# Comparison constants moved into a PSUM bank, with the transpose and output banks merged and placing built in one instruction per part

A Trainium2 kernel in raw Bass, reviewed for correctness before it was run.

## The reference

~~~python
import numpy as np
import jax
import jax.numpy as jnp
def _softmax(x, axis=-1):
    return jax.nn.softmax(x, axis=axis)
def _gelu(x):
    return jax.nn.gelu(x, approximate=True)
def _silu(x):
    return jax.nn.silu(x)
def _sigmoid(x):
    return jax.nn.sigmoid(x)
def _layernorm(x, axis=-1, eps=1e-05):
    m = jnp.mean(x, axis=axis, keepdims=True)
    v = jnp.var(x, axis=axis, keepdims=True)
    return (x - m) / jnp.sqrt(v + eps)
def _scatter_add(tgt, idx, src, axis=0):
    return tgt.at[idx].add(src)
def _segment_sum(src, seg, n):
    return jax.ops.segment_sum(src, seg, n)
kernel_name = 'mk_gnn_preln_d1_gnn_r8_08bc4e'
def setup_inputs(seed: int=0):
    np.random.seed(seed)
    _w = jnp.asarray
    def _rec_inputs():
        import jax
        import jax.numpy as jnp
        _gk = jax.random.key(seed)
        x = -0.0003713 + 1 * jax.random.normal(jax.random.fold_in(_gk, 1), (12500, 128), jnp.float32)
        _s = jax.random.randint(jax.random.fold_in(_gk, 2), (200000,), 0, 12500, jnp.int32)
        _d = jax.random.randint(jax.random.fold_in(_gk, 3), (200000,), 0, 12500, jnp.int32)
        _loop = jnp.arange(12500, dtype=jnp.int32)
        src = jnp.concatenate([_s, _d, _loop])
        dst = jnp.concatenate([_d, _s, _loop])
        _o = jnp.argsort(dst, stable=True)
        src = src[_o]
        dst = dst[_o]
        edge_attr_48 = -4.21973e-05 + 0.999841 * jax.random.normal(jax.random.fold_in(_gk, 12), (412500, 48), jnp.float32)
        return (x, src, dst, edge_attr_48)
    x, src, dst, edge_attr_48 = _rec_inputs()
    def _L0_gnn_setup():
        import jax, jax.numpy as jnp
        import numpy as np
        N_NODES = 12500
        N_EDGES = 200000
        NODE_DIM = 128
        EDGE_DIM = 48
        GLOBAL_DIM = 64
        N_GRAPHS = 64
        HIDDEN = 256
        key = jax.random.key(seed)
        ks = jax.random.split(key, 9)
        nodes = jax.random.normal(ks[0], (N_NODES, NODE_DIM), dtype=jnp.float32)
        edges = jax.random.normal(ks[1], (N_EDGES, EDGE_DIM), dtype=jnp.float32)
        edge_index = jax.random.randint(ks[2], (2, N_EDGES), 0, N_NODES, dtype=jnp.int64)
        batch = jnp.sort(jax.random.randint(ks[3], (N_NODES,), 0, N_GRAPHS, dtype=jnp.int64))
        graph_globals = jax.random.normal(ks[4], (N_GRAPHS, GLOBAL_DIM), dtype=jnp.float32)
        in_dim = NODE_DIM + EDGE_DIM + GLOBAL_DIM
        s1 = 1.0 / np.sqrt(in_dim)
        s2 = 1.0 / np.sqrt(HIDDEN)
        W1 = jax.random.uniform(ks[5], (in_dim, HIDDEN), minval=-s1, maxval=s1, dtype=jnp.float32)
        b1 = jax.random.uniform(ks[6], (HIDDEN,), minval=-s1, maxval=s1, dtype=jnp.float32)
        W2 = jax.random.uniform(ks[7], (HIDDEN, NODE_DIM), minval=-s2, maxval=s2, dtype=jnp.float32)
        b2 = jax.random.uniform(ks[8], (NODE_DIM,), minval=-s2, maxval=s2, dtype=jnp.float32)
        return {'nodes': nodes, 'edges': edges, 'edge_index': edge_index, 'batch': batch, 'graph_globals': graph_globals, 'W1': W1, 'b1': b1, 'W2': W2, 'b2': b2}
    _L0_gnn_all = _L0_gnn_setup()
    _L0_gnn_in = {k: v for k, v in _L0_gnn_all.items() if k in ('graph_globals', 'W1', 'b1', 'W2', 'b2')}
    del _L0_gnn_all
    return {'x': x, 'src': src, 'dst': dst, 'edge_attr_48': edge_attr_48, 'L0_gnn_graph_globals': _L0_gnn_in['graph_globals'], 'L0_gnn_W1': _L0_gnn_in['W1'], 'L0_gnn_b1': _L0_gnn_in['b1'], 'L0_gnn_W2': _L0_gnn_in['W2'], 'L0_gnn_b2': _L0_gnn_in['b2']}
def reference(x, src, dst, edge_attr_48, L0_gnn_graph_globals, L0_gnn_W1, L0_gnn_b1, L0_gnn_W2, L0_gnn_b2):
    import jax
    import jax.numpy as jnp
    def _L0_gnn_ref(nodes, edges, edge_index, batch, graph_globals, W1, b1, W2, b2):
        import jax, jax.numpy as jnp
        import numpy as np
        N_NODES = 12500
        N_EDGES = 200000
        NODE_DIM = 128
        EDGE_DIM = 48
        GLOBAL_DIM = 64
        N_GRAPHS = 64
        HIDDEN = 256
        recv = edge_index[1]
        agg = jax.ops.segment_sum(edges, recv, num_segments=N_NODES)
        u = graph_globals[batch]
        x = jnp.concatenate([nodes, agg, u], axis=1)
        h = jax.nn.relu(x @ W1 + b1)
        return h @ W2 + b2
    edge_index = jnp.stack([src, dst])
    batch0 = jnp.zeros((12500,), jnp.int32)
    h = jnp.maximum(_layernorm(x, axis=-1), 0.0)
    x = x + _L0_gnn_ref(h, edge_attr_48, edge_index, batch0, L0_gnn_graph_globals, L0_gnn_W1, L0_gnn_b1, L0_gnn_W2, L0_gnn_b2)
    return x
_drawn_inputs = setup_inputs
def setup_inputs(seed=0):
    import zlib
    import numpy as np
    out = dict(_drawn_inputs(seed))
    spreads = {}
    factors = {'L0_gnn_b1': 4.149}
    for name, (base, spread) in spreads.items():
        noise = np.random.default_rng([zlib.crc32(name.encode()), seed]).standard_normal(out[name].shape)
        drawn = base * np.exp(spread * noise) if base else spread * noise
        out[name] = jnp.asarray(drawn.astype(out[name].dtype))
    for name, factor in factors.items():
        out[name] = (out[name] * factor).astype(out[name].dtype)
    return out
~~~

## The kernel before

This version passed the check below.

Parts that the change does not touch are left out, as marked.

~~~python
import concourse.bass as bass
from concourse import mybir
from contextlib import ExitStack
P = 128
EDGES_PER_ROW = 7
WINDOW = 32
F_NODE, F_EDGE, F_GLOBAL, HIDDEN = 128, 48, 64, 256
QUADS = ((0, 4), (4, 4), (8, 4), (12, 4), (16, 3))
QUAD_WINDOW = ((0, 124), (100, 236), (204, 348), (0, 124), (96, 212))
PART_QUADS = ((0, 1, 2), (3, 4))
PART_GROUP = (0, 12)
PART_WINDOW = (348, 212)
GROUPS = 19
NQ = len(QUADS)
LAST_QUADS = ((0, 4), (4, 1))
LAST_GROUPS = 5
TILE = 512
NJ = TILE // P
STACK, STACK_LOW = 112, 64
EPS = 1e-5
class At:
    def __init__(self, c, i=0):
        self.c, self.i = c, i
        self.static = isinstance(i, int)
        self.value = c + 2 * i if self.static else i * 2 + c
        self.parity = c % 2
        self.third = self.value % 3 if self.static else 0
        self.value_is_last = False
    def plus(self, n):
        return At(self.c + n, self.i)
    @property
    def turn(self):
        return self.i + self.c // 2
    def below(self, n):
        return self.static and self.value < n
class Again:
    def __init__(self, tiles, m):
        self.m, self.static, self.parity, self.third = m, False, 0, 0
        self.value = m + tiles
        self.value_is_last = isinstance(m, int)
    def below(self, n):
        return False
def gnn_kernel(nc, x, dst, edges, graph_globals, w1, b1, w2, b2, out):
    fp32, fp32r, i32 = mybir.dt.float32, mybir.dt.float32r, mybir.dt.int32
    ALU = mybir.AluOpType
    ACT = mybir.ActivationFunctionType
    AX = mybir.AxisListType
# ... lines 48 to 61 left out
    ROW = EDGES_PER_ROW * F_EDGE
    STEP_COLS = GROUPS * EDGES_PER_ROW
# ... lines 64 to 72 left out
    with ctx:
        def sb(name, shape, dt=fp32):
            return ctx.enter_context(nc.sbuf_tensor(name, shape, dt))
        def bank(name):
            return ctx.enter_context(nc.psum_tensor(name, [P, 512], fp32))
        def sem(name):
            return ctx.enter_context(nc.semaphore(name))
        edge_buf = [sb(f"edge_buf{p}", [P, GROUPS, ROW]) for p in range(2)]
        onehot = sb("onehot", [P, STEP_COLS, WINDOW])
        group_sums = [sb(f"group_sums{h}", [P, len(PART_QUADS[h]), F_EDGE]) for h in range(2)]
        placing = [sb(f"placing{h}", [P, len(PART_QUADS[h]), NJ, 36]) for h in range(2)]
        agg = sb("agg", [F_EDGE, NJ, strip])
        dst_rows = sb("dst_rows", [P, blocks, group_edges + 1], i32)
# ... lines 86 to 92 left out
        last_f = sb("last_f", [steps, GROUPS])
        first_rel = sb("first_rel", [steps, GROUPS + 1])
        last_rel = sb("last_rel", [steps, GROUPS])
        tests = sb("tests", [steps, 6, GROUPS])
        low_limit = sb("low_limit", [steps, GROUPS])
        high_limit = sb("high_limit", [steps, GROUPS])
        group_live = sb("group_live", [steps, GROUPS])
        final_node = sb("final_node", [steps, GROUPS])
        spread = sb("spread", [steps, NQ, 4, WINDOW])
        position = sb("position", [P, NQ * steps])
        step_base_i = sb("step_base_i", [1, n_bases], i32)
        step_base_f = sb("step_base_f", [1, n_bases])
        base_floor = sb("base_floor", [1, n_bases])
        step_base = sb("step_base", [1, n_bases], i32)
        step_base4 = sb("step_base4", [1, n_bases], i32)
        worst_all = sb("worst_all", [1, 1])
        violation = sb("violation", [P, blocks + 1])
        worst = sb("worst", [P, 1])
        general_flag = sb("general_flag", [1, 1], i32)
        ramp = sb("ramp", [P, WINDOW])
        node_ramp = sb("node_ramp", [P, NJ, P])
        ones = sb("ones", [P, P])
        ident = sb("ident", [P, P])
# ... lines 116 to 138 left out
        hidden = [sb(f"hidden{p}", [P, 2, TILE]) for p in range(2)]
        mlp_out = sb("mlp_out", [P, NJ, F_NODE])
        general_edges = edge_buf[1][:, 0, :]
        general_dst = edge_buf[1][:, 1, 0:STEP_COLS].bitcast(i32).rearrange("p (g r) -> p g r", r=EDGES_PER_ROW)
        general_rel = edge_buf[1][:, 2, 0:STEP_COLS]
        general_onehot = onehot[:, 0:EDGES_PER_ROW * TILE // WINDOW, :]\
            .rearrange("p (r c) w -> p r (c w)", r=EDGES_PER_ROW)
        group_bank = [bank(f"group_bank{h}") for h in range(2)]
        window_bank = [bank(f"window_bank{h}") for h in range(2)]
        turned_bank, out_bank = bank("turned_bank"), bank("out_bank")
        hidden_bank = [bank(f"hidden_bank{c}") for c in range(2)]
        dst_in = [sem(f"dst_in{b}") for b in range(blocks)]
        tables_in = [sem(f"tables_in{n}") for n in range(2)]
        bases_in = sem("bases_in")
        weights_in = sem("weights_in")
        edges_in = [[sem(f"edges_in{p}{q}") for q in range(NQ)] for p in range(2)]
        x_in = [sem(f"x_in{p}") for p in range(2)]
        stored = [sem(f"stored{p}") for p in range(2)]
        last_stored = sem("last_stored")
        consts_ready = sem("consts_ready")
        eps_ready = sem("eps_ready")
        ident_ready = sem("ident_ready")
        zeros_ready = sem("zeros_ready")
        ends_zeroed = sem("ends_zeroed")
        agg_zeroed = sem("agg_zeroed")
        rel_rows_ready = sem("rel_rows_ready")
        rel_turned = sem("rel_turned")
        rel_ready = sem("rel_ready")
        spread_ready = sem("spread_ready")
        position_turned = sem("position_turned")
        position_ready = sem("position_ready")
        bias_summed = sem("bias_summed")
        bias_ready = sem("bias_ready")
        setup_chain = sem("setup_chain")
        places_chain = sem("places_chain")
        base_ready = sem("base_ready")
        neg_first_ready = sem("neg_first_ready")
        setup_scalar = sem("setup_scalar")
        onehot_ready = sem("onehot_ready")
        edges_used = sem("edges_used")
        sums_copied = [sem(f"sums_copied{h}") for h in range(2)]
        placing_ready = [sem(f"placing_ready{h}") for h in range(2)]
        window_ready = [sem(f"window_ready{h}") for h in range(2)]
        agg_added = sem("agg_added")
# ... lines 183 to 188 left out
        x_turned = sem("x_turned")
        turned_copied = sem("turned_copied")
        hidden_ready = sem("hidden_ready")
        hidden_copied = sem("hidden_copied")
        out_ready = sem("out_ready")
        xb_ready = sem("xb_ready")
        out_copied = sem("out_copied")
        out_added = sem("out_added")
        last_added = sem("last_added")
# ... lines 198 to 213 left out
        def last_tile():
            k = At(tiles - 1)
            k.value_is_last = True
            return k
        def quads_of(s):
            return LAST_QUADS if s.static and s.value == steps - 1 else QUADS
        def part_quads(s, h):
            if s.static and s.value == steps - 1:
                return PART_QUADS[0][:len(LAST_QUADS)] if h == 0 else ()
# ... lines 223 to 253 left out
        def _(sp):
# ... lines 255 to 272 left out
            def load_quad(s, q):
                g0, ng = quads_of(s)[q]
                if not s.below(2):
                    sp.wait_ge(edges_used, s.plus(-2).value * NQ + q + 1)
                e0 = last_edge0 if s.static and s.value == steps - 1 else s.value * step_edges
                src = edge_view[bass.ds((e0 + g0 * group_edges) * F_EDGE, ng * group_edges * F_EDGE)]
# ... lines 279 to 349 left out
            with sp.If(flag > 0):
# ... lines 351 to 361 left out
                def tile(k):
                    load_x(k)
                    if k.value_is_last:
                        sp.wait_ge(out_added, k.value + 1)
                        store_last(k, stored[0])
                    else:
                        store(k)
                general_tiles(sp, tile)
                sp.wait_ge(stored[0], 16 * (tiles // 2 + tiles))
        @block.gpsimd
        def _(pool):
            chain = [0]
            def link(ins):
                chain[0] += 1
                ins.then_inc(places_chain, 1)
                pool.wait_ge(places_chain, chain[0])
            def places():
                pool.wait_ge(consts_ready, 2 * NQ + 8)
                link(pool.tensor_copy(first_rel[:, 0:GROUPS], low_limit[:, :]))
                pool.wait_ge(base_ready, 2)
                link(pool.tensor_copy(base_f[:, :], base_i[:, :]))
                for h, (g0, g1) in enumerate(((0, PART_GROUP[1]), (PART_GROUP[1], GROUPS))):
                    link(pool.tensor_scalar(first_rel[:, g0:g1], ends_i[:, g0:g1, 0], base_f[:, h:h + 1], None,
                                            ALU.subtract))
                padded = first_rel[:, :].unsqueeze(2).to_broadcast([steps, 4 * NQ, WINDOW])
                steps_ramp = ramp[0:steps, :].unsqueeze(1).to_broadcast([steps, 4 * NQ, WINDOW])
                pool.tensor_tensor(spread[:, :, :, :].rearrange("s q j w -> s (q j) w"), padded, steps_ramp,
                                   ALU.add).then_inc(spread_ready, 1)
            pool.memset(ones[:, :], 1.0).then_inc(ident_ready, 1)
            pool.wait_ge(ident_ready, 1)
            pool.affine_select(out=ident[:, :], in_=ones[:, :], compare_op=ALU.is_equal, fill=0.0,
                               base=0, pattern=[[-1, P]], channel_multiplier=1).then_inc(ident_ready, 1)
            pool.memset(ends_i[:, :, :], 0).then_inc(ends_zeroed, 1)
            pool.memset(eps_col[:, :], EPS).then_inc(eps_ready, 1)
            pool.iota(ramp[:, :], [[1, WINDOW]], base=0, channel_multiplier=0,
                      allow_small_or_imprecise_dtypes=True).then_inc(consts_ready, 1)
            pool.iota(node_ramp[:, :, :], [[1, NJ], [NJ, P]], base=0, channel_multiplier=0,
                      allow_small_or_imprecise_dtypes=True).then_inc(consts_ready, 1)
            pool.memset(first_rel[:, GROUPS:], 0.0).then_inc(consts_ready, 1)
            pool.iota(final_node[:, 0:PART_GROUP[1]], [[0, PART_GROUP[1]]], base=-TILE, channel_multiplier=TILE,
                      allow_small_or_imprecise_dtypes=True).then_inc(consts_ready, 1)
            pool.iota(final_node[:, PART_GROUP[1]:], [[0, GROUPS - PART_GROUP[1]]], base=0, channel_multiplier=TILE,
                      allow_small_or_imprecise_dtypes=True).then_inc(consts_ready, 1)
            pool.iota(base_floor[:, :].rearrange("o (s h) -> o s h", h=2), [[TILE, steps], [TILE, 2]], base=-TILE,
                      channel_multiplier=0, allow_small_or_imprecise_dtypes=True).then_inc(consts_ready, 1)
            pool.affine_select(out=group_live[:, :], in_=ones[0:steps, 0:GROUPS], compare_op=ALU.is_ge, fill=0.0,
                               base=n_groups - 1, pattern=[[-1, GROUPS]], channel_multiplier=-GROUPS)\
                .then_inc(consts_ready, 1)
            for (g0, ng), (low, high) in zip(QUADS, QUAD_WINDOW):
                pool.memset(low_limit[:, g0:g0 + ng], float(low)).then_inc(consts_ready, 1)
                pool.memset(high_limit[:, g0:g0 + ng], float(high - 1)).then_inc(consts_ready, 1)
            pool.memset(violation[:, :], 0.0).then_inc(consts_ready, 1)
            pool.dma_start(step_base_i[0:1, 0:2 * full_steps], bass.AP(
                tensor=dst.tensor, offset=0,
# ... lines 416 to 438 left out
            def add_out(k):
                pool.wait_ge(out_copied, k.value + 2)
                pool.wait_ge(xb_ready, k.value + 1)
                if isinstance(k, Again):
# ... lines 443 to 461 left out
        def _(act):
# ... lines 463 to 481 left out
            def copy_sums(s, h):
                quads = part_quads(s, h)
                act.wait_ge(edges_used, s.value * NQ + quads[-1] + 1)
                if s.value > 0:
                    act.wait_ge(window_ready[h], s.value)
# ... lines 487 to 490 left out
                for n0, n1, rows in pieces:
                    act.activation(group_sums[h][0:rows, n0:n1, :],
                                   group_bank[h][0:rows, n0 * F_EDGE:n1 * F_EDGE]
                                   .rearrange("p (q f) -> p q f", f=F_EDGE), ACT.Copy).then_inc(sums_copied[h], 1)
            def deviate(k):
                nj = strips_of(k)
# ... lines 497 to 507 left out
            def copy_turned(k):
# ... lines 509 to 514 left out
                act.activation(normed_t[k.parity][:, 0:cols], turned_bank[:, 0:cols], ACT.Copy)\
                   .then_inc(turned_copied, 1)
            def tile_high(k):
                if isinstance(k, Again):
                    act.wait_ge(general_added, 2 * tiles + 1)
                    act.wait_ge(hidden_ready, k.value * 2)
                else:
                    act.wait_ge(agg_added, min(2 * k.value + 3, all_adds))
                    if not k.below(2):
                        act.wait_ge(hidden_ready, 2 * k.value - 2)
                act.activation(sums_tile(k, 0), agg_tile(k), ACT.Copy).then_inc(tile_high_ready, 1)
            def relu_hidden(k):
                if isinstance(k, Again):
# ... lines 528 to 535 left out
            def copy_out(k):
# ... lines 537 to 540 left out
                act.activation(mlp_out[:, :, :].rearrange("p j f -> p (j f)")[:, 0:cols], out_bank[:, 0:cols],
                               ACT.Copy).then_inc(out_copied, 1)
            def load_ends(n):
                act.dma_start(ends_i[0:full_steps, :, n:n + 1], bass.AP(
# ... lines 545 to 555 left out
            def zero_strip(j):
                act.wait_ge(zeros_ready, 1)
                act.activation(agg[:, j, :], zeros[:, 0:1].to_broadcast([F_EDGE, strip]), ACT.Copy)\
                   .then_inc(agg_zeroed, 1)
            def split_weights():
                act.wait_ge(weights_in, 8 * 16)
                act.wait_ge(stacks_zeroed, 3)
                act.activation(w1_high[:, :], w1_edge[:, :], ACT.Copy).then_inc(w1_high_ready, 1)
            def bias():
                act.wait_ge(bias_summed, 1)
                for c in range(2):
                    act.activation(hidden_bias[:, c:c + 1], out_bank[:, c:c + 1], ACT.Identity,
                                   bias=b1_col[:, c:c + 1]).then_inc(bias_ready, 1)
                act.wait_ge(bias_ready, 2)
            act.sem_inc(hidden_copied, 2)
            act.sem_inc(out_copied, 1)
            zero_strip(2)
            copy_sums(At(0), 0)
            relative(1)
            act.wait_ge(position_turned, 1)
            act.activation(position[:, :], out_bank[:, 0:NQ * steps], ACT.Copy).then_inc(position_ready, 1)
            zero_strip(3)
            copy_sums(At(0), 1)
            copy_rel(1)
            relative(2)
            deviate(At(0))
            normalise(At(0))
            load_ends(1)
            copy_sums(At(1), 0)
            copy_rel(2)
# ... lines 586 to 629 left out
        def _(dve):
            chain = [0]
            def link(ins):
                chain[0] += 1
                ins.then_inc(setup_chain, 1)
                dve.wait_ge(setup_chain, chain[0])
            def first_relative():
                dve.wait_ge(dst_in[0], 16)
                dve.tensor_scalar(rel_rows[:, 0, :], dst_rows[:, 0, 0:group_edges], dst_rows[:, 0, 0:1], None,
                                  ALU.subtract).then_inc(rel_rows_ready, 1)
                r0, r1 = halves[1]
                dve.wait_ge(rel_turned, 2)
# ... lines 642 to 660 left out
            def check_windows():
# ... lines 662 to 664 left out
                for h, (g0, g1) in enumerate(((0, PART_GROUP[1]), (PART_GROUP[1], GROUPS))):
                    link(dve.tensor_scalar(last_rel[:, g0:g1], last_f[:, g0:g1], base_f[:, h:h + 1], None,
                                           ALU.subtract))
                link(dve.tensor_tensor(tests[:, 0, :], last_rel[:, :], first_rel[:, 0:GROUPS], ALU.subtract))
                link(dve.tensor_scalar(tests[:, 0, :], tests[:, 0, :], float(1 - WINDOW), None, ALU.add))
                link(dve.tensor_tensor(tests[:, 1, :], low_limit[:, :], first_rel[:, 0:GROUPS], ALU.subtract))
                link(dve.tensor_tensor(tests[:, 2, :], last_rel[:, :], high_limit[:, :], ALU.subtract))
                link(dve.tensor_tensor(tests[:, 3, :], final_node[:, :], first_f[:, :], ALU.subtract))
                link(dve.tensor_scalar(tests[:, 4, :], last_f[:, :], float(1 - nodes), None, ALU.add))
                link(dve.tensor_scalar(tests[:, 5, :], first_f[:, :], -1.0, None, ALU.mult))
                link(dve.tensor_tensor(tests[:, :, :], tests[:, :, :],
                                       group_live[:, :].unsqueeze(1).to_broadcast([steps, 6, GROUPS]), ALU.mult))
                link(dve.tensor_reduce(violation[0:steps, blocks:], tests[:, :, :].rearrange("s a g -> s (a g)"),
                                       AX.X, ALU.max))
                dve.tensor_reduce(worst[:, :], violation[:, :], AX.X, ALU.max).then_inc(worst_ready, 1)
            def make_onehot(s, q):
                if s.value >= steps or q >= len(quads_of(s)):
                    return
                g0, ng = quads_of(s)[q]
                if s.value > 0:
                    dve.wait_ge(edges_used, (s.value - 1) * NQ + q + 1)
                cols, c0 = ng * EDGES_PER_ROW, g0 * EDGES_PER_ROW
                r0 = s.value * STEP_COLS + c0
                dve.tensor_tensor(
                    onehot[:, c0:c0 + cols, :],
                    rel[:, r0:r0 + cols].unsqueeze(2).to_broadcast([P, cols, WINDOW]),
                    ramp[:, :].unsqueeze(1).to_broadcast([P, cols, WINDOW]),
                    ALU.is_equal).then_inc(onehot_ready, 1)
            def make_placing(s, h):
                if s.value == 0:
                    dve.wait_ge(position_ready, 1)
                else:
                    dve.wait_ge(window_ready[h], s.value)
                for n, q in enumerate(part_quads(s, h)):
                    low, high = QUAD_WINDOW[q]
                    rows = quads_of(s)[q][1] * WINDOW
                    dve.tensor_scalar(placing[h][0:rows, n, :, 0:(high - low) // NJ],
                                       node_ramp[0:rows, :, low // NJ:high // NJ],
                                       position[0:rows, q * steps + s.value:q * steps + s.value + 1], None,
                                       ALU.is_equal).then_inc(placing_ready[h], 1)
            def add_window(s, h):
                width = PART_WINDOW[h] // NJ
                n = 2 * s.value + h
                base = dve.value_load(step_base4[0:1, n:n + 1], min_val=0, max_val=(nodes - 1) // NJ)
                place = agg[:, :, bass.ds(base, width)]
                dve.wait_ge(window_ready[h], s.value + 1)
                if n > 0:
                    dve.wait_ge(agg_added, n)
                dve.tensor_tensor(place, place, window_bank[h][0:F_EDGE, :]
                                  .rearrange("f (j i) -> f j i", j=NJ)[:, :, 0:width], ALU.add)\
                    .then_inc(agg_added, 1)
            def moments(k):
                dve.wait_ge(*x_landed(k))
                if not k.below(1):
                    dve.wait_ge(shift_ready, k.value)
                for j in range(strips_of(k)):
                    dve.bn_stats(bn6[:, j, :], x_buf[k.parity][:, j, :]).then_inc(moments_halfway, 1)
            def join_moments(k):
                if k.static:
                    dve.wait_ge(moments_halfway, moments_before(k) + strips_of(k))
                for j in range(strips_of(k)):
                    dve.bn_aggr(mean_var[:, j, :], bn6[:, j, :]).then_inc(moments_ready, 1)
            def invert(k):
                dve.wait_ge(deviation_ready, k.value + 1)
                if not k.below(1):
                    dve.wait_ge(normed, k.value)
                nj = strips_of(k)
# ... lines 732 to 736 left out
            def tile_low(k):
                dve.wait_ge(tile_high_ready, k.value + 1)
                dve.tensor_tensor(sums_tile(k, STACK_LOW), agg_tile(k), sums_tile(k, 0).bitcast(fp32), ALU.subtract)\
                   .then_inc(tile_low_ready, 1)
            def last_out(k, bank, n):
                nj = strips_of(k)
                dve.wait_ge(out_ready, n)
                dve.wait_ge(xb_ready, n)
                dve.wait_ge(stored[k.parity], k.turn * 16)
                dve.tensor_tensor(out_buf[k.parity][:, 0:nj, :],
                                  bank[:, 0:nj * P].rearrange("p (j f) -> p j f", j=nj),
                                  xb_buf[k.third][:, 0:nj, :], ALU.add).then_inc(last_added, 1)
            first_relative()
            dve.wait_ge(consts_ready, 2 * NQ + 8)
            dve.wait_ge(rel_ready, 2)
            for q in PART_QUADS[0]:
                make_onehot(At(0), q)
            part_bases()
            for q in PART_QUADS[1]:
                make_onehot(At(0), q)
            for q in PART_QUADS[0]:
                make_onehot(At(1), q)
            step_bases()
            make_placing(At(0), 0)
            make_placing(At(0), 1)
            moments(At(0))
            join_moments(At(0))
            invert(At(0))
            for q in PART_QUADS[1]:
                make_onehot(At(1), q)
            dve.wait_ge(agg_zeroed, 4)
            for s in range(1, full_steps):
                n = At(s + 1)
# ... lines 770 to 785 left out
                if s == 1:
                    dve.wait_ge(w1_high_ready, 1)
                    dve.tensor_tensor(w1_low[:, :], w1_edge[:, :], w1_high[:, :].bitcast(fp32), ALU.subtract)\
                       .then_inc(w1_split, 1)
                if s == blocks:
                    dve.wait_ge(rel_ready, 2 * blocks)
                    c0 = first_last * EDGES_PER_ROW
                    link(dve.memset(rel[0:masked_rows, c0:c0 + EDGES_PER_ROW], -1.0))
                    link(dve.memset(rel[0:masked_rows + 1, c0:c0 + masked_rest], -1.0))
            second, last = At(tiles - 2), last_tile()
            add_window(At(full_steps - 1), 0)
            moments(last)
            make_placing(At(steps - 1), 0)
            tile_low(At(tiles - 3))
            join_moments(last)
            invert(last)
            add_window(At(full_steps - 1), 1)
            add_window(At(steps - 1), 0)
            tile_low(second)
            tile_low(last)
            for b in range(blocks):
                check_sorted(b)
            check_windows()
            last_out(second, out_bank, tiles - 1)
            last_out(last, turned_bank, tiles)
            dve.wait_ge(worst_shared, 1)
            dve.tensor_reduce(worst_all[0:1, :], group_bank[1][0:1, 0:P], AX.X, ALU.max).then_inc(setup_chain, 1)
            dve.wait_ge(setup_chain, chain[0] + 1)
            dve.tensor_scalar(general_flag[:, :], worst_all[0:1, :], 0.0, None, ALU.is_gt).then_inc(flag_ready, 1)
            dve.wait_ge(flag_ready, 1)
            flag = dve.value_load(general_flag[0:1, 0:1], min_val=0, max_val=1)
            with dve.If(flag > 0):
                dve.sem_inc(general_staged, 1)
                dve.sem_inc(general_added, 1)
                dve.wait_ge(stored[0], 16 * (tiles // 2))
                dve.wait_ge(stored[1], 16 * (tiles // 2) + 16)
                dve.wait_ge(last_stored, 16)
                dve.sem_inc(out_copied, 2)
                dve.sem_inc(out_added, 2)
                def chunk(b, n, group0, ng):
                    cols = ng * EDGES_PER_ROW
                    dve.wait_ge(general_dst_in, n * 16 + 16)
                    dve.wait_ge(general_staged, group0 * 2 + 1)
                    dve.tensor_copy(general_rel[:, 0:cols], general_dst[:, 0:ng, :].rearrange("p g r -> p (g r)"))\
                        .then_inc(general_rel_chain, 1)
                    dve.wait_ge(general_rel_chain, n * 3 + 1)
# ... lines 832 to 838 left out
                    with dve.Fori(0, ng) as g:
# ... lines 840 to 845 left out
                        dve.tensor_tensor(
# ... lines 847 to 850 left out
                            .to_broadcast([P, EDGES_PER_ROW, TILE]),
                            ALU.is_equal).then_inc(general_staged, 1)
                with dve.Fori(0, tiles) as b:
                    with dve.Fori(0, full_steps) as c:
# ... lines 855 to 872 left out
        def _(pe):
# ... lines 874 to 885 left out
            def sum_quad(s, q):
                g0, ng = quads_of(s)[q]
                h = 0 if q in PART_QUADS[0] else 1
                n = q - PART_QUADS[h][0]
                p = s.parity
                pe.wait_ge(edges_in[p][q], s.turn * 16 + 16)
                pe.wait_ge(onehot_ready, s.value * NQ + q + 1)
                if n == 0 and not s.below(1):
                    pe.wait_ge(sums_copied[h], s.value * (h + 1))
                for r in range(EDGES_PER_ROW):
                    for j in range(ng):
                        done = pe.matmul(
                            group_bank[h][WINDOW * j:WINDOW * (j + 1), n * F_EDGE:(n + 1) * F_EDGE],
                            onehot[:, (g0 + j) * EDGES_PER_ROW + r, :],
                            edge_buf[p][:, g0 + j, r * F_EDGE:(r + 1) * F_EDGE],
                            start=(r == 0), stop=(r == EDGES_PER_ROW - 1))
                done.then_inc(edges_used, 1)
            def sum_part(s, h, clock=0):
                for q in part_quads(s, h):
                    sum_quad(s, q)
                    keep_clock(clock, turned_bank)
            def place(s, h):
                quads = part_quads(s, h)
                last = s.static and s.value == steps - 1
                pe.wait_ge(sums_copied[h], s.value + 2 if last else s.plus(1).value * (h + 1))
                pe.wait_ge(placing_ready[h], s.value * len(PART_QUADS[h]) + len(quads))
                if not s.below(1):
                    pe.wait_ge(agg_added, s.value * 2 + h - 1)
                bank = window_bank[h][0:F_EDGE, :].rearrange("f (j i) -> f j i", j=NJ)
                for n, q in enumerate(quads):
                    low, high = QUAD_WINDOW[q]
                    rows = quads_of(s)[q][1] * WINDOW
                    done = pe.matmul(bank[:, :, low // NJ:high // NJ], group_sums[h][0:rows, n, :],
                                     placing[h][0:rows, n, :, 0:(high - low) // NJ],
                                     start=(n == 0), stop=(n == len(quads) - 1), skip_group_check=True)
                done.then_inc(window_ready[h], 1)
            def turn_x(k):
                pe.wait_ge(normed, k.value + 1)
                if not k.below(1):
                    pe.wait_ge(turned_copied, k.value)
                for j in range(strips_of(k)):
                    done = pe.transpose(turned_bank[:, j * P:(j + 1) * P], normed_x[:, j, :], ident[:, :])
                done.then_inc(x_turned, 1)
            def first_layer(k):
                pe.wait_ge(turned_copied, k.value + 1)
                cols = strips_of(k) * P
                for c in range(2):
                    pe.wait_ge(hidden_copied, k.value * 2 + c + 1)
                    pe.matmul(hidden_bank[c][:, 0:cols], w1_node[:, c * P:(c + 1) * P], normed_t[k.parity][:, 0:cols],
                              start=True, stop=False)
                    if c == 0:
                        pe.wait_ge(tile_low_ready, k.value + 1)
                    pe.matmul(hidden_bank[c][:, 0:cols], w1_high[:, c * P:(c + 1) * P], tile_sums[k.parity][:, 0:cols],
                              start=False, stop=False)
                    pe.matmul(hidden_bank[c][:, 0:cols], w1_low[:, c * P:(c + 1) * P], tile_sums[k.parity][:, 0:cols],
                              start=False, stop=True).then_inc(hidden_ready, 1)
            def second_layer(k, to_bank=out_bank):
                pe.wait_ge(hidden_copied, k.value * 2 + 4)
                if to_bank is out_bank:
                    pe.wait_ge(out_copied, k.value + 1)
                for j in range(strips_of(k)):
                    for c in range(2):
                        done = pe.matmul(to_bank[:, j * P:(j + 1) * P], hidden[k.parity][:, c, j * P:(j + 1) * P],
                                         w2_sb[:, c, :], start=(c == 0), stop=(c == 1))
                done.then_inc(out_ready, 1)
            def turn_places():
                pe.wait_ge(spread_ready, 1)
                for q in range(NQ):
                    done = pe.transpose(out_bank[:, q * steps:(q + 1) * steps],
                                        spread[:, q, :, :].rearrange("s j w -> s (j w)"), ident[0:steps, 0:steps])
                done.then_inc(position_turned, 1)
            def sum_bias():
                pe.wait_ge(position_ready, 1)
                pe.wait_ge(weights_in, 8 * 16)
                for c in range(2):
                    done = pe.matmul(out_bank[:, c:c + 1], w1_global[:, c * P:(c + 1) * P], global_col[:, :],
                                     start=True, stop=True)
                done.then_inc(bias_summed, 1)
            def keep_clock(n, bank):
                ones16 = ones[:, :].bitcast(mybir.dt.bfloat16)
                for _ in range(n):
                    pe.matmul(bank[:, 0:2 * P], ones16[:, 0:P], ones16[:, :], start=True, stop=True)
            def step(s):
                sum_part(s, 0)
                place(s.plus(-1), 1)
                turn_x(s.plus(-1))
                if not s.below(2):
                    first_layer(s.plus(-2))
                sum_part(s, 1)
                place(s, 0)
                if not s.below(2):
                    second_layer(s.plus(-2))
            def share_worst():
                pe.wait_ge(worst_ready, 1)
                pe.wait_ge(sums_copied[1], full_steps * 2)
                pe.transpose(group_bank[1][0:1, 0:P], worst[:, :], ident[:, :]).then_inc(worst_shared, 1)
            pe.wait_ge(ident_ready, 2)
            keep_clock(14, turned_bank)
            turn_rel(0)
            keep_clock(8, turned_bank)
            sum_part(At(0), 0, clock=2)
            sum_part(At(0), 1, clock=2)
            turn_places()
            turn_rel(1)
            sum_part(At(1), 0)
            place(At(0), 0)
            place(At(0), 1)
            turn_rel(2)
            turn_x(At(0))
            sum_part(At(1), 1)
            turn_rel(3)
            place(At(1), 0)
            sum_bias()
            pe.wait_ge(w1_split, 1)
            pe.wait_ge(rel_ready, 2 * blocks)
            with pe.Fori(1, full_steps // 2) as i:
                step(At(0, i))
                step(At(1, i))
            final, third, second, last = At(steps - 1), At(tiles - 3), At(tiles - 2), last_tile()
            place(At(full_steps - 1), 1)
            turn_x(second)
            sum_part(final, 0)
            first_layer(third)
            place(final, 0)
            turn_x(last)
            second_layer(third)
            first_layer(second)
            first_layer(last)
            second_layer(second)
            second_layer(last, turned_bank)
            share_worst()
            pe.wait_ge(flag_ready, 1)
            flag = pe.value_load(general_flag[0:1, 0:1], min_val=0, max_val=1)
            with pe.If(flag > 0):
                pe.wait_ge(zeros_ready, 1)
                pe.sem_inc(general_used, 1)
                bank_g = window_bank[0][0:F_EDGE, :]
                def chunk(group0, ng):
                    with pe.Fori(0, ng) as g:
# ... lines 1025 to 1043 left out
_INS = ["x", "dst", "edge_attr_48", "L0_gnn_graph_globals", "L0_gnn_W1", "L0_gnn_b1", "L0_gnn_W2", "L0_gnn_b2"]
def kernel(**inputs):
# ... lines 1046 to 1051 left out
    for name in _INS:
        a = _np.ascontiguousarray(inputs[name])
        arrays[f"in_{name}"] = a
        args.append(nc.dram_tensor(f"in_{name}", a.shape, _mybir.dt.from_np(a.dtype), kind="ExternalInput").ap())
    shape = arrays["in_x"].shape
    args.append(nc.dram_tensor("out_0", shape, _mybir.dt.from_np(_np.dtype("float32")), kind="ExternalOutput").ap())
# ... lines 1058 to 1060 left out
~~~

## The change

The two small tables that VectorE compares against, the 32-wide ramp and the per-step group positions, are to live in a PSUM bank, so that the one-hot and placing instructions take one operand from SBUF and one from PSUM. To free that bank, the transposed node tile and the second layer's output share `out_bank`, with new waits separating the two uses. Positions are stored relative to each quad's window start, so one `tensor_tensor` builds all placing matrices of a part. The last tile's output goes to `group_bank[0]`, and the clock-keeping matmuls go to `window_bank[0]`.

~~~diff
--- before.py
+++ after.py
@@ -9,8 +9,9 @@
 QUAD_WINDOW = ((0, 124), (100, 236), (204, 348), (0, 124), (96, 212))
 PART_QUADS = ((0, 1, 2), (3, 4))
 PART_GROUP = (0, 12)
 PART_WINDOW = (348, 212)
+PLACE_WIDTH = (36, 31)
 GROUPS = 19
 NQ = len(QUADS)
 LAST_QUADS = ((0, 4), (4, 1))
 LAST_GROUPS = 5
@@ -98,9 +99,9 @@
         high_limit = sb("high_limit", [steps, GROUPS])
         group_live = sb("group_live", [steps, GROUPS])
         final_node = sb("final_node", [steps, GROUPS])
         spread = sb("spread", [steps, NQ, 4, WINDOW])
-        position = sb("position", [P, NQ * steps])
+        place_rel = sb("place_rel", [steps, GROUPS + 1])
         step_base_i = sb("step_base_i", [1, n_bases], i32)
         step_base_f = sb("step_base_f", [1, n_bases])
         base_floor = sb("base_floor", [1, n_bases])
         step_base = sb("step_base", [1, n_bases], i32)
@@ -144,9 +145,13 @@
         general_onehot = onehot[:, 0:EDGES_PER_ROW * TILE // WINDOW, :]\
             .rearrange("p (r c) w -> p r (c w)", r=EDGES_PER_ROW)
         group_bank = [bank(f"group_bank{h}") for h in range(2)]
         window_bank = [bank(f"window_bank{h}") for h in range(2)]
-        turned_bank, out_bank = bank("turned_bank"), bank("out_bank")
+        out_bank = bank("out_bank")
+        turned_bank = out_bank
+        const_bank = bank("const_bank")
+        ramp_const = const_bank[:, 0:WINDOW]
+        position_const = const_bank[:, WINDOW:WINDOW + NQ * steps].rearrange("p (q s) -> p q s", s=steps)
         hidden_bank = [bank(f"hidden_bank{c}") for c in range(2)]
         dst_in = [sem(f"dst_in{b}") for b in range(blocks)]
         tables_in = [sem(f"tables_in{n}") for n in range(2)]
         bases_in = sem("bases_in")
@@ -166,8 +171,9 @@
         rel_ready = sem("rel_ready")
         spread_ready = sem("spread_ready")
         position_turned = sem("position_turned")
         position_ready = sem("position_ready")
+        ramp_ready = sem("ramp_ready")
         bias_summed = sem("bias_summed")
         bias_ready = sem("bias_ready")
         setup_chain = sem("setup_chain")
         places_chain = sem("places_chain")
@@ -382,9 +388,10 @@
                 link(pool.tensor_copy(base_f[:, :], base_i[:, :]))
                 for h, (g0, g1) in enumerate(((0, PART_GROUP[1]), (PART_GROUP[1], GROUPS))):
                     link(pool.tensor_scalar(first_rel[:, g0:g1], ends_i[:, g0:g1, 0], base_f[:, h:h + 1], None,
                                             ALU.subtract))
-                padded = first_rel[:, :].unsqueeze(2).to_broadcast([steps, 4 * NQ, WINDOW])
+                link(pool.tensor_tensor(place_rel[:, 0:GROUPS], first_rel[:, 0:GROUPS], low_limit[:, :], ALU.subtract))
+                padded = place_rel[:, :].unsqueeze(2).to_broadcast([steps, 4 * NQ, WINDOW])
                 steps_ramp = ramp[0:steps, :].unsqueeze(1).to_broadcast([steps, 4 * NQ, WINDOW])
                 pool.tensor_tensor(spread[:, :, :, :].rearrange("s q j w -> s (q j) w"), padded, steps_ramp,
                                    ALU.add).then_inc(spread_ready, 1)
             pool.memset(ones[:, :], 1.0).then_inc(ident_ready, 1)
@@ -396,9 +403,9 @@
             pool.iota(ramp[:, :], [[1, WINDOW]], base=0, channel_multiplier=0,
                       allow_small_or_imprecise_dtypes=True).then_inc(consts_ready, 1)
             pool.iota(node_ramp[:, :, :], [[1, NJ], [NJ, P]], base=0, channel_multiplier=0,
                       allow_small_or_imprecise_dtypes=True).then_inc(consts_ready, 1)
-            pool.memset(first_rel[:, GROUPS:], 0.0).then_inc(consts_ready, 1)
+            pool.memset(place_rel[:, GROUPS:], 0.0).then_inc(consts_ready, 1)
             pool.iota(final_node[:, 0:PART_GROUP[1]], [[0, PART_GROUP[1]]], base=-TILE, channel_multiplier=TILE,
                       allow_small_or_imprecise_dtypes=True).then_inc(consts_ready, 1)
             pool.iota(final_node[:, PART_GROUP[1]:], [[0, GROUPS - PART_GROUP[1]]], base=0, channel_multiplier=TILE,
                       allow_small_or_imprecise_dtypes=True).then_inc(consts_ready, 1)
@@ -571,10 +578,8 @@
             act.sem_inc(out_copied, 1)
             zero_strip(2)
             copy_sums(At(0), 0)
             relative(1)
-            act.wait_ge(position_turned, 1)
-            act.activation(position[:, :], out_bank[:, 0:NQ * steps], ACT.Copy).then_inc(position_ready, 1)
             zero_strip(3)
             copy_sums(At(0), 1)
             copy_rel(1)
             relative(2)
@@ -687,22 +692,21 @@
                 r0 = s.value * STEP_COLS + c0
                 dve.tensor_tensor(
                     onehot[:, c0:c0 + cols, :],
                     rel[:, r0:r0 + cols].unsqueeze(2).to_broadcast([P, cols, WINDOW]),
-                    ramp[:, :].unsqueeze(1).to_broadcast([P, cols, WINDOW]),
+                    ramp_const.unsqueeze(1).to_broadcast([P, cols, WINDOW]),
                     ALU.is_equal).then_inc(onehot_ready, 1)
             def make_placing(s, h):
                 if s.value == 0:
                     dve.wait_ge(position_ready, 1)
                 else:
                     dve.wait_ge(window_ready[h], s.value)
-                for n, q in enumerate(part_quads(s, h)):
-                    low, high = QUAD_WINDOW[q]
-                    rows = quads_of(s)[q][1] * WINDOW
-                    dve.tensor_scalar(placing[h][0:rows, n, :, 0:(high - low) // NJ],
-                                       node_ramp[0:rows, :, low // NJ:high // NJ],
-                                       position[0:rows, q * steps + s.value:q * steps + s.value + 1], None,
-                                       ALU.is_equal).then_inc(placing_ready[h], 1)
+                q0, nq, width = PART_QUADS[h][0], len(part_quads(s, h)), PLACE_WIDTH[h]
+                dve.tensor_tensor(placing[h][:, 0:nq, :, 0:width],
+                                  node_ramp[:, :, 0:width].unsqueeze(1).to_broadcast([P, nq, NJ, width]),
+                                  position_const[:, q0:q0 + nq, s.value:s.value + 1].unsqueeze(3)
+                                  .to_broadcast([P, nq, NJ, width]),
+                                  ALU.is_equal).then_inc(placing_ready[h], 1)
             def add_window(s, h):
                 width = PART_WINDOW[h] // NJ
                 n = 2 * s.value + h
                 base = dve.value_load(step_base4[0:1, n:n + 1], min_val=0, max_val=(nodes - 1) // NJ)
@@ -745,10 +749,12 @@
                 dve.wait_ge(stored[k.parity], k.turn * 16)
                 dve.tensor_tensor(out_buf[k.parity][:, 0:nj, :],
                                   bank[:, 0:nj * P].rearrange("p (j f) -> p j f", j=nj),
                                   xb_buf[k.third][:, 0:nj, :], ALU.add).then_inc(last_added, 1)
+            dve.wait_ge(consts_ready, 2 * NQ + 8)
+            dve.tensor_copy(ramp_const, ramp[:, :]).then_inc(ramp_ready, 1)
             first_relative()
-            dve.wait_ge(consts_ready, 2 * NQ + 8)
+            dve.wait_ge(ramp_ready, 1)
             dve.wait_ge(rel_ready, 2)
             for q in PART_QUADS[0]:
                 make_onehot(At(0), q)
             part_bases()
@@ -756,8 +762,11 @@
                 make_onehot(At(0), q)
             for q in PART_QUADS[0]:
                 make_onehot(At(1), q)
             step_bases()
+            dve.wait_ge(position_turned, 1)
+            dve.tensor_copy(position_const.rearrange("p q s -> p (q s)"), out_bank[:, 0:NQ * steps])\
+               .then_inc(position_ready, 1)
             make_placing(At(0), 0)
             make_placing(At(0), 1)
             moments(At(0))
             join_moments(At(0))
@@ -806,9 +815,9 @@
             for b in range(blocks):
                 check_sorted(b)
             check_windows()
             last_out(second, out_bank, tiles - 1)
-            last_out(last, turned_bank, tiles)
+            last_out(last, group_bank[0], tiles)
             dve.wait_ge(worst_shared, 1)
             dve.tensor_reduce(worst_all[0:1, :], group_bank[1][0:1, 0:P], AX.X, ALU.max).then_inc(setup_chain, 1)
             dve.wait_ge(setup_chain, chain[0] + 1)
             dve.tensor_scalar(general_flag[:, :], worst_all[0:1, :], 0.0, None, ALU.is_gt).then_inc(flag_ready, 1)
@@ -902,14 +911,14 @@
                 done.then_inc(edges_used, 1)
             def sum_part(s, h, clock=0):
                 for q in part_quads(s, h):
                     sum_quad(s, q)
-                    keep_clock(clock, turned_bank)
+                    keep_clock(clock, window_bank[0])
             def place(s, h):
                 quads = part_quads(s, h)
                 last = s.static and s.value == steps - 1
                 pe.wait_ge(sums_copied[h], s.value + 2 if last else s.plus(1).value * (h + 1))
-                pe.wait_ge(placing_ready[h], s.value * len(PART_QUADS[h]) + len(quads))
+                pe.wait_ge(placing_ready[h], s.value + 1)
                 if not s.below(1):
                     pe.wait_ge(agg_added, s.value * 2 + h - 1)
                 bank = window_bank[h][0:F_EDGE, :].rearrange("f (j i) -> f j i", j=NJ)
                 for n, q in enumerate(quads):
@@ -920,8 +929,14 @@
                                      start=(n == 0), stop=(n == len(quads) - 1), skip_group_check=True)
                 done.then_inc(window_ready[h], 1)
             def turn_x(k):
                 pe.wait_ge(normed, k.value + 1)
+                if isinstance(k, Again):
+                    pe.wait_ge(out_copied, k.value + 1)
+                elif not k.below(1):
+                    pe.wait_ge(out_copied, min(k.value, tiles - 2) if k.static else k.value)
+                else:
+                    pe.wait_ge(position_ready, 1)
                 if not k.below(1):
                     pe.wait_ge(turned_copied, k.value)
                 for j in range(strips_of(k)):
                     done = pe.transpose(turned_bank[:, j * P:(j + 1) * P], normed_x[:, j, :], ident[:, :])
@@ -942,8 +957,11 @@
             def second_layer(k, to_bank=out_bank):
                 pe.wait_ge(hidden_copied, k.value * 2 + 4)
                 if to_bank is out_bank:
                     pe.wait_ge(out_copied, k.value + 1)
+                    if not isinstance(k, Again):
+                        ahead = 3 if k.static and k.value == tiles - 3 else 2
+                        pe.wait_ge(turned_copied, k.plus(ahead).value)
                 for j in range(strips_of(k)):
                     for c in range(2):
                         done = pe.matmul(to_bank[:, j * P:(j + 1) * P], hidden[k.parity][:, c, j * P:(j + 1) * P],
                                          w2_sb[:, c, :], start=(c == 0), stop=(c == 1))
@@ -954,9 +972,9 @@
                     done = pe.transpose(out_bank[:, q * steps:(q + 1) * steps],
                                         spread[:, q, :, :].rearrange("s j w -> s (j w)"), ident[0:steps, 0:steps])
                 done.then_inc(position_turned, 1)
             def sum_bias():
-                pe.wait_ge(position_ready, 1)
+                pe.wait_ge(turned_copied, 1)
                 pe.wait_ge(weights_in, 8 * 16)
                 for c in range(2):
                     done = pe.matmul(out_bank[:, c:c + 1], w1_global[:, c * P:(c + 1) * P], global_col[:, :],
                                      start=True, stop=True)
@@ -979,11 +997,11 @@
                 pe.wait_ge(worst_ready, 1)
                 pe.wait_ge(sums_copied[1], full_steps * 2)
                 pe.transpose(group_bank[1][0:1, 0:P], worst[:, :], ident[:, :]).then_inc(worst_shared, 1)
             pe.wait_ge(ident_ready, 2)
-            keep_clock(14, turned_bank)
+            keep_clock(14, window_bank[0])
             turn_rel(0)
-            keep_clock(8, turned_bank)
+            keep_clock(8, window_bank[0])
             sum_part(At(0), 0, clock=2)
             sum_part(At(0), 1, clock=2)
             turn_places()
             turn_rel(1)
@@ -996,8 +1014,9 @@
             turn_rel(3)
             place(At(1), 0)
             sum_bias()
             pe.wait_ge(w1_split, 1)
+            pe.wait_ge(bias_ready, 2)
             pe.wait_ge(rel_ready, 2 * blocks)
             with pe.Fori(1, full_steps // 2) as i:
                 step(At(0, i))
                 step(At(1, i))
@@ -1011,9 +1030,9 @@
             second_layer(third)
             first_layer(second)
             first_layer(last)
             second_layer(second)
-            second_layer(last, turned_bank)
+            second_layer(last, group_bank[0])
             share_worst()
             pe.wait_ge(flag_ready, 1)
             flag = pe.value_load(general_flag[0:1, 0:1], min_val=0, max_val=1)
             with pe.If(flag > 0):
~~~

## The check

The check is the build for the chip, then a run in the instruction-level simulator with its race detector on. The run must end, and the outputs must be finite and agree with the reference within bounds. The ways it can end:

A. it passes
B. a data race: two accesses to the same memory (SBUF, PSUM or DRAM) that nothing orders, a PSUM bank conflict among them
C. a semaphore race: a wait that different increments can meet, or an increment or clear that is not ordered with a wait and can change what the wait sees
D. deadlock or hang: instructions wait on each other for ever, whether the build finds the cycle, the simulator stops, or the run times out
E. NaN or inf turns up in an output or on the way
F. wrong values: finite, but they differ from the reference by more than the check allows
G. a read of memory that was never written or still holds another tile's data, or an access out of bounds
H. the build refuses the kernel: no space, an operand or instruction that the hardware rules do not allow, or a check of the builder such as low-precision accumulation
I. the chip stops the program with an error

## The review, before the run

The sizes are 12500 nodes and 412500 edges. That gives 461 groups, `full_steps` = 24, `steps` = 25, `tiles` = 25 and `blocks` = 4.

**Bank budget.** Two group, two window, `out_bank`, `const_bank` and two hidden banks make eight. `const_bank` uses 32 + 125 = 157 of 512 columns. Only VectorE touches it.

**Shared `out_bank`, steady state.** PE writes in the order `turn_x(s-1)`, `second_layer(s-2)`, `turn_x(s)`.
- `out_copied` starts at 1, so the copy of tile k-2 brings it to k. `turn_x(k)` waits for exactly k, and also for `turned_copied >= k`.
- `second_layer(k)` follows `turn_x(k+1)` and waits for `turned_copied >= k+2` and `out_copied >= k+1`. Both readers are covered.

**Shared `out_bank`, tail.**
- `turn_x(23)` and `turn_x(24)` both follow `second_layer(21)`. The wait `min(k.value, tiles - 2)` = 23 is the copy of tile 21.
- `second_layer(22)` follows `turn_x(24)` and waits for 22+3 = 25. `second_layer(23)` also waits for 25.
- ACT copies tiles 0..22, so `out_copied` reaches 24, which is what `second_layer(23)` needs.

**Shared `out_bank`, prologue.**
- The transposed positions are read by VectorE. `turn_x(At(0))` waits on `position_ready`.
- `sum_bias` waits for `turned_copied >= 1`. The first loop `turn_x` comes after `pe.wait_ge(bias_ready, 2)`.

**Fallback path.** After `dve.sem_inc(out_copied, 2)` the count is 26. `turn_x(Again)` waits for m+26.

**Last tile in `group_bank[0]`.** `place(final, 0)` waits for `sums_copied[0]` >= 26, both pieces of the final copy. That precedes `second_layer(last, group_bank[0])` on PE. VectorE reads after `out_ready >= 25`, and `share_worst` writes the other group bank.

**`keep_clock` into `window_bank[0]`.** It runs only before the first `place`. The first placing matmul has `start=True`. The Trainium skill's PSUM page says this clears the written bits of the whole bank over the quadrants written, so later quads overwrite or add as in any other step. `turn_rel` is not shown. The old order keeps it out of `turned_bank`, the window banks and `out_bank`, so it likely uses the hidden banks: `keep_clock`, `place` and `sum_bias` follow it with no wait on its copies.

**Placing.**
- `node_ramp` holds j + 4i. Window starts 0, 100, 204, 0, 96 are multiples of 4, so subtracting `low_limit` preserves each match.
- Needed widths are 31, 34, 36 and 31, 29. `PLACE_WIDTH` (36, 31) covers them.
- Extra rows for the three-group quad and the final step are defined but unread. Column `GROUPS` of `place_rel` is zeroed.
- One increment per step matches `s.value + 1`, ending at 25 and 24.
- `check_windows` still reads the unshifted `first_rel`.

**Operand rules.** Each `tensor_tensor` takes one PSUM input, within the skill's limit. The placing instruction has three free dimensions, and the skill's DVE operands page describes this layout as three 3-D patterns. PSUM writes are fp32.

**Start-up waits.** Pool raises `consts_ready` 18 times = 2·5+8, before it waits on another engine. The VectorE work that `position_turned` depends on, the bases and the step-0 one-hots among it, is all issued earlier. ACT loses its wait on `position_turned`. `load_ends(1)` stays ordered behind Pool's table reads, because `normalise(At(0))` needs `invert(At(0))`, which VectorE issues after its own wait.

**Least trusted place.** ACT's unchanged order is partly out of sight. The merged bank needs at least three things of it:
- `copy_out(k-2)` must come before `copy_turned(k)`.
- `copy_turned(At(0))` must come before `bias()`, and `bias()` before step 2.
- `copy_turned(last)` must come before `copy_out` of tile 22.

Any other order is a deadlock. The visible prologue follows PE order, ending at `copy_rel(2)`, just before the point for `copy_turned(At(0))`. `split_weights` must already precede step 2 because of `w1_split`. The special cases `ahead = 3` and `tiles - 2` follow the tail order exactly. Following PE order satisfies all three.

Chances: A 0.76, B 0.05, C 0.02, D 0.09, E 0.01, F 0.02, G 0.01, H 0.03, I 0.01.

Forecast: A

## The result

The version passed the check. It also gave the right result on a Trainium2 chip.

## An earlier try

An earlier version of this change failed with a data race:

~~~text
PsumBankConflict: PSUM bank conflict (core 0): PE WRITE(out_bank) and the earlier Activation READ(out_bank) both use PSUM bank 4, partitions 0-31, and nothing orders them: the earlier instruction is Activation instruction #40 and engine PE is only synchronized with Activation instructions through #38. Two engines may not access one 2048-byte PSUM bank within the same 32-partition quadrant at the same time, reads included and whether or not their bytes overlap (here partitions 0-127 on Activation and 0-127 on PE): the bank is one single-ported RAM per partition and the hardware does not arbitrate. On trn2 the NEFF runs to completion and NRT reports TRAINIUM_NC_ERROR_TYPE_PSUM_COLLISION (NRT_EXEC_COMPLETED_WITH_ERR, code 1004), a colliding read can return corrupted data and a colliding Activation or DVE write is mostly dropped; measured for every pairing of a PE write, an Activation read or write and a DVE read or write in one block, clean across quadrants and across banks. Order the two with a semaphore wait, or put them on different banks. (neuron-cc's scheduler fences such pairs, in a pass concourse does not run; Tile serializes the accesses to each PSUM bank.)
[cut]
~~~

From that version to this one:

~~~diff
--- before.py
+++ after.py
@@ -1009,18 +1009,19 @@
             place(At(0), 0)
             place(At(0), 1)
             turn_rel(2)
             turn_x(At(0))
             sum_part(At(1), 1)
             turn_rel(3)
             place(At(1), 0)
             sum_bias()
             pe.wait_ge(w1_split, 1)
+            pe.wait_ge(bias_ready, 2)
             pe.wait_ge(rel_ready, 2 * blocks)
             with pe.Fori(1, full_steps // 2) as i:
                 step(At(0, i))
                 step(At(1, i))
             final, third, second, last = At(steps - 1), At(tiles - 3), At(tiles - 2), last_tile()
             place(At(full_steps - 1), 1)
             turn_x(second)
             sum_part(final, 0)
             first_layer(third)
~~~

## Which parts matter

Each of these was run through the same check:

- the change without its part at lines 911 to 946 (from `pe.wait_ge(placing_ready[h], s.value * len(PART_QUADS[h]) + len(quads)`) of the kernel before: deadlocked ("DeadlockException: Deadlock detected! / simulate(): machine quiescent with 20 timeline(s) still parked — deadlock: /   core 0 I-100: parked on SemWait { wait: SyncWait { sync_type: semaphore, id: 144, ant_name: Some("edges_used"), wait_mode: sem_ge_imm, wait_value: Some(9), wait_reg: None }, receive_overhead_ns: 0 }")

## Why

The sizes behind the counts are 25 tiles, 25 steps and 24 full steps. Banks are few, so most of the risk is in `out_bank`, which `turned_bank = out_bank` now makes one bank with two uses.

**The bias read, decided by the earlier try.** On PE the order is `sum_bias()`, then the loop, whose first trip calls `turn_x` for tile 1. `bias()` on ScalarE reads columns of `out_bank` between the two. Tile 1's own waits do not cover that read:
- `out_copied >= 1` is already met by the seed `act.sem_inc(out_copied, 1)`.
- `turned_copied >= 1` was already waited for in `sum_bias`.
- `normed >= 2` is raised in code left out of the print; since the earlier try raced, it did not cover the read either.

The earlier version raced there: "PE WRITE(out_bank) and the earlier Activation READ(out_bank)". The only difference to this version is `pe.wait_ge(bias_ready, 2)` before the loop. The message does not name the two functions. That they are `bias` and `turn_x` follows from the code and from the one-line repair.

**The placing count, decided by the run with a part left out.** `make_placing` now raises `placing_ready[h]` once per step. `place` must therefore wait for `s.value + 1`.

With the old wait, `place(At(0), 0)` asks for 0·3 + 3 = 3. VectorE's `make_placing(At(0), 0)` comes first and gives 1. Its next increment of that semaphore belongs to step 1, which first waits for `window_ready[0] >= 1`. That is raised at the end of `place(At(0), 0)`. PE waits for VectorE, and VectorE waits for PE.

The tool text fits. Before `place(At(0), 0)`, PE has run 3 + 2 + 3 = 8 quads. The ninth `edges_used` comes from `sum_part(At(1), 1)`, later in PE's code, and an instruction is parked on value 9. The same left-out part also held the new waits in `turn_x` and `second_layer`, so this run says nothing about those alone.

**Steady state of `out_bank`.** The copy of tile k-2 brings `out_copied` to k, for which `turn_x(k)` waits. `second_layer(k)` follows `turn_x(k+1)` and waits for `turned_copied` at k+2.

**The tail.** Two special values follow the changed order:
- `turn_x(last)` stands before `second_layer(third)`. Without `min(k.value, tiles - 2)` it would wait for 24, the copy of tile 22, whose matmuls come later on PE. That would deadlock (not run).
- `ahead = 3` makes `second_layer(third)` wait for the copy of tile 24's transpose. With 2, it could write the bank while ScalarE still reads it, unless hidden ScalarE order prevents this (not run).

**The last tile.** `second_layer(last, group_bank[0])` follows `place(final, 0)`, which waits for `sums_copied[0] >= 26`. Had the call kept `turned_bank`, `to_bank is out_bank` would be true and it would wait for `out_copied >= 25`. By the counts that reaches only 24 before the fallback adds two, so PE would hang (not run).

**Constants and numerics.** Only VectorE touches `const_bank`. `ramp_ready` and `position_ready` separate its copies from its reads. `node_ramp` holds j + 4i and every window start is a multiple of 4, so subtracting `low_limit` keeps each match. Widths 36 and 31 cover the widest window of each part.

**Not settled.** No run isolates the waits in `turn_x` and `second_layer`. The one for tile 0, `pe.wait_ge(position_ready, 1)`, looks redundant: PE has already passed `placing_ready`, which VectorE raises after its own wait on `position_ready` (not run). Nothing shown says whether the general path under `flag > 0` was exercised.

## On a chip

The chip run gave the right result, so this program works there on the inputs tried. It does not prove every `out_bank` pair ordered; the order rests on the race detector and on the waits in the code. Nothing shown says whether the change made the kernel faster.

## The review in hindsight

The forecast of A was right. The deciding step was the prologue check of the shared bank: "The first loop `turn_x` comes after `pe.wait_ge(bias_ready, 2)`". That is exactly the line whose absence made the earlier try race.

The review also counted "One increment per step matches `s.value + 1`", which is the place where the run with a part left out deadlocked. Its tail counts explain both special values, `tiles - 2` and `ahead = 3`.

It treated the order of ScalarE's copies, partly out of sight, as the least certain matter. It listed three orderings and what would follow otherwise, which was a fair place to put its 0.09 for a deadlock. The first, written for every k, does not hold for the last tile: there the third reverses it, because `turn_x(last)` precedes `second_layer(third)`.

One step is thin. The steady-state rule, "the copy of tile k-2 brings it to k", has no such tile for k = 1, where the seed of `out_copied` meets the wait. The review had the right line for that trip but did not say that it alone among the visible waits protects the bias read.

## What to carry to other kernels

When two uses are merged into one PSUM bank, list every engine that reads or writes the bank, one-time set-up accesses included, and find the wait that orders each access with the next one by another engine; two engines' reads of one bank and quadrant collide as well. A semaphore with a seeded start value may already be met on the first trip and order nothing there. When several instructions are fused into one, recount each semaphore they raised and change every wait with them: here the old threshold alone accounts for a deadlock.
